# A change to a kernel

A Trainium2 kernel in raw Bass. Each change is traced through the code before it is run; then its result is given, and at the end why.

## The inputs

From the reference program:

~~~python
kernel_name = 'mk_macaron_d1_jaxref_r8_ae5a44'
~~~

The reference program's inputs, by name, type and shape:

~~~text
L0_attn_x: float32 [1, 2048, 128]
L0_attn_W_DQ: float32 [64, 8]
L0_attn_W_UQ: float32 [8, 64]
L0_attn_W_DKV: float32 [128, 8]
L0_attn_W_UKV: float32 [16, 128]
L0_attn_W_QR: float32 [64, 8]
L0_attn_W_KR: float32 [64, 8]
L0_attn_W_O: float32 [8, 8]
L0_attn_q_norm_w: float32 [8]
L0_attn_k_norm_w: float32 [8]
L0_ffn_wqkv: float32 [2, 128, 1536]
L0_ffn_q_scale: float32 [2, 64]
L0_ffn_k_scale: float32 [2, 64]
L0_ffn_wo: float32 [2, 512, 128]
L0_ffn_ln_g: float32 [2, 128]
L0_ffn_ln_b: float32 [2, 128]
L0_ffn_w1: float32 [2, 128, 682]
L0_ffn_b1: float32 [2, 682]
L0_ffn_w2: float32 [2, 341, 128]
L0_ffn_b2: float32 [2, 128]
~~~

## The kernel

This version passes the check below. Parts that the changes do not touch are left out, as marked.

~~~python
import numpy as np
from contextlib import ExitStack
import concourse.bass as bass
from concourse import mybir
def macaron_kernel(nc: bass.Bass, I: dict, out: bass.AP):
    f32 = mybir.dt.float32
    bf16 = mybir.dt.bfloat16
    ALU = mybir.AluOpType
    ACT = mybir.ActivationFunctionType
    AX = mybir.AxisListType
    P = 128
    NTOK, DIM = I["L0_attn_x"].shape[1:]
    T = NTOK // P
    DEPTH = I["L0_ffn_wqkv"].shape[0]
    HEADS, DH, WIN = 8, 64, 64
    INNER = HEADS * DH
    PAIRS = HEADS // 2
    HID = I["L0_ffn_w2"].shape[1]
    HC = -(-HID // P)
    HT_ = HC * P
    G = 4
    NG = T // G
    MH, HD = 16, 8
    MG = MH // 4
    VW = 16
    LN_EPS = 1e-5
    RMS_EPS = 1.1920929e-07
    MSCALE = HD ** -0.5
    with ExitStack() as ctx:
        def sb(name, shape, dt=f32):
            return ctx.enter_context(nc.sbuf_tensor(name, shape, dt))
        def sem(name):
            return ctx.enter_context(nc.semaphore(name))
# ... lines 34 to 38 left out
        s_ssum = sem("ssum")
        s_qk_scaled = sem("qk_scaled")
        s_rope_terms = sem("rope_terms")
        s_x_T = sem("x_T")
        s_attn_add = sem("attn_add")
        s_h_stats = sem("h_stats")
        s_h_norm = sem("h_norm")
        s_ff_out = sem("ff_out")
        s_mla_free = sem("mla_free")
        s_m_ms = sem("m_ms")
        s_qk_T = sem("qk_T")
        s_score = sem("score")
        s_kz0 = sem("kz0")
        s_score_max = sem("score_max")
        s_prob_T = sem("prob_T")
        s_h_T = sem("h_T")
        s_pv = sem("pv")
# ... lines 56 to 69 left out
        s_proj = sem("proj")
        s_p_exp = sem("p_exp")
        s_p_norm = sem("p_norm")
        s_qk_sq = sem("qk_sq")
        s_qk_rnorm = sem("qk_rnorm")
        s_rope_sum = sem("rope_sum")
# ... lines 76 to 81 left out
        s_x_in = sem("x_in")
# ... lines 83 to 91 left out
        s_o_ev0 = sem("o_ev0")
        s_o_ev1 = sem("o_ev1")
        s_qk = sem("qk")
        s_v = sem("v")
        s_q_Tev = sem("q_Tev")
        s_k_Tev = sem("k_Tev")
        s_prob_Tev = sem("prob_Tev")
        s_v_ev = sem("v_ev")
        s_x_copy = sem("x_copy")
# ... lines 101 to 129 left out
        xa = [sb("xa0", [P, T + 1, DIM]), sb("xa1", [P, T + 1, DIM])]
        wqkv = sb("wqkv", [P, DEPTH, 3 * INNER])
        wo = sb("wo", [P, DEPTH, PAIRS, DIM])
# ... lines 133 to 139 left out
        ident = sb("ident", [P, P])
# ... lines 141 to 149 left out
        banks = ctx.enter_context(nc.psum_tensor("banks", [P, 8, 512], f32))
        psum = [banks[:, i, :] for i in range(8)]
        psA = [0, 1]
        BM, BC = 2, 3
        psB = [4, 6]
        ARENA = 38400
        arena = sb("arena", [P, ARENA])
        at = [0]
        def view(shape, dt=f32):
            n = int(np.prod(shape[1:])) * (4 if dt == f32 else 2) // 4
            v = arena[:, at[0]:at[0] + n]
            at[0] += n
            assert at[0] <= ARENA
            if dt != f32:
                v = v.bitcast(dt)
            names = "abcdef"[:len(shape) - 1]
            if len(shape) > 2:
                v = v.rearrange(f"p ({' '.join(names)}) -> p {' '.join(names)}", **{c: s for c, s in zip(names, shape[1:])})
            return v
        rot = view([P, T, 2, 2, DH])
        rts = view([P, T, 2, 2, DH])
        xs = view([P, 2, DIM])
        hT = view([P, 2, P + 1])
        sqb = view([P, 2 * INNER])
        ss = view([P, 2, 16])
        rn = view([P, 2, 16])
        ra = view([P, 2 * INNER])
        rb = view([P, 2 * INNER])
        qk = view([P, 2 * INNER])
        va = view([P, 2, INNER])
        vm = view([P, 2, INNER])
# ... lines 181 to 187 left out
        oT = view([P, 2, PAIRS, P])
# ... lines 189 to 211 left out
        SW = MH * HD
# ... lines 213 to 230 left out
        NL = 2 * DEPTH
        QS = ((0, 1, 5), (2, 3), (6,))
        KS = ((3, 5, 6), (1, 2), (0,))
        MS = 4
        NKZ = []
        for L in range(NL):
            NKZ.append((NKZ[-1] if NKZ else 0) + 1 + 2 * (L % DEPTH == 0))
        NQ = NTOK // 512
        CH = [(g, q) for g in range(MG) for q in (range(NQ) if g % 2 == 0 else reversed(range(NQ)))]
        A_PER_S, M_LAG, C_LAG = 2, 6, 3
# ... lines 241 to 263 left out
        def emit(ev):
            sched.append(ev)
            for d in due:
                d[0] -= 1
            while due and due[0][0] <= 0:
                sched.append(due.pop(0)[1])
            if ev[0] == "P":
                due.append([M_LAG, ("M", ev[1])])
# ... lines 272 to 288 left out
        def _(sp):
            x_v = I["L0_attn_x"].rearrange("b (t p) d -> p (b t) d", p=P)
            for h in range(2):
                sp.dma_start(xm[:, h * T // 2:(h + 1) * T // 2, :], x_v[:, h * T // 2:(h + 1) * T // 2, :]).then_inc(s_x_in, 16)
            sp.dma_start(ident[:], I["c_ident"]).then_inc(s_const_in, 16)
            sp.dma_start(shift[:], I["c_shift"]).then_inc(s_const_in, 16)
            sp.dma_start(mask_in, I["c_masks"]).then_inc(s_const_in, 16)
            sp.dma_start(bdm, I["c_bdmask"]).then_inc(s_const_in, 16)
            sp.dma_start(wqkv[:], I["L0_ffn_wqkv"].rearrange("l k n -> k l n")).then_inc(s_const_in, 16)
            for l in range(DEPTH):
                sp.dma_start(wo[:, l], I["L0_ffn_wo"][l].rearrange("(c k) n -> k c n", k=P)).then_inc(s_const_in, 16)
            for f in range(2):
                if f:
                    sp.wait_ge(s_mla_done, 1)
                sp.dma_start(rot[:], I["c_rot"]).then_inc(s_rot_in, 16)
            sp.wait_ge(s_fin, 1)
            sp.dma_start(out.rearrange("b (t p) d -> p (b t) d", p=P), xm[:]).then_inc(s_stored, 16)
            sp.wait_ge(s_stored, 16)
        NCONST = 16 * 7
        @block.gpsimd
        def _(pool):
# ... lines 310 to 336 left out
            def ln_rstd(n):
                pool.wait_ge(s_ln_var, n)
                nc.gpsimd.tensor_tensor(rstd[:], mv[:, :, 1], nhalf[:, 0:T], ALU.pow).then_inc(s_ln_rstd, 1)
            def layer(L):
                x_in = xa[L % 2]
                pool.wait_ge(s_layer_free, L + 1)
                nc.gpsimd.memset(kring[:, :, 1, 1, :], 0.0).then_inc(s_kz0, 1)
                if L % DEPTH == 0:
                    nc.gpsimd.memset(vm[:, 0, :], 0.0).then_inc(s_kz0, 1)
                    nc.gpsimd.memset(qbd[:], 0.0).then_inc(s_kz0, 1)
                for i in range(-2, T):
                    K = T * L + i
                    if i >= 0:
                        pool.wait_ge(s_ssum, K + 1)
                        if K > 1:
                            pool.wait_ge(s_qk_scaled, K - 1)
                        nc.gpsimd.tensor_tensor(rn[:, i % 2], ss[:, i % 2], nhalf[:, 0:16], ALU.pow).then_inc(s_qk_rnorm, 1)
                        pool.wait_ge(s_rope_terms, K + 1)
                        nc.gpsimd.tensor_tensor(ra[:], ra[:], rb[:], ALU.add).then_inc(s_rope_sum, 1)
                    if i + 2 < T:
                        k = i + 2
                        if K + 1 > 0:
                            pool.wait_ge(s_x_T, K + 1)
                        nc.gpsimd.tensor_copy(xs[:, k % 2], x_in[:, k + 1, :]).then_inc(s_x_copy, 1)
                pool.wait_ge(s_attn_add, T * (L + 1))
                for i in range(-2, NG):
                    g = i + 2
                    Gk = NG * L + g
                    if g < NG:
                        if Gk > 1:
                            pool.wait_ge(s_h_norm, Gk - 1)
                        nc.gpsimd.tensor_copy(hb[:, g % 2, :, 0:DIM // 2], x_in[:, 1 + G * g:1 + G * (g + 1), 0:DIM // 2]).then_inc(s_h_left, 1)
                        pool.wait_ge(s_h_stats, Gk + 1)
                        nc.gpsimd.tensor_tensor(frs[:, g % 2], fve[:, g % 2], nhalf[:, 0:G], ALU.pow).then_inc(s_h_rstd, 1)
                    g = i
                    Gk = NG * L + g
                    if g >= 0:
                        if Gk > 1:
                            pool.wait_ge(s_ff_out, Gk - 1)
                        nc.gpsimd.tensor_tensor(xb2[:, g % 2], x_in[:, 1 + G * g:1 + G * (g + 1), :],
                                                b2[:, L % DEPTH, :].unsqueeze(1).to_broadcast([P, G, DIM]), ALU.add).then_inc(s_x_bias, 1)
            ln_rstd(1)
            for L in range(DEPTH):
# ... lines 380 to 400 left out
        def _(act):
            sc = nc.scalar
            def layer(L):
                for i in range(-1, T + 1):
                    k = i - 1
                    K, Ki, N = T * L + k, T * L + i, T * L + i + 1
                    if 0 <= i < T:
                        act.wait_ge(s_qk, Ki + 1)
                        if Ki > 0:
                            act.wait_ge(s_ssum, Ki)
                        sc.activation(sqb[:, 0:INNER], psum[0], ACT.Square)
                        sc.activation(sqb[:, INNER:], psum[1], ACT.Square).then_inc(s_qk_sq, 1)
                    if 0 <= k < T:
                        act.wait_ge(s_qk_T, K + 1)
                        if K > 0:
                            act.wait_ge(s_score, 2 * K)
                        if k == 0:
                            act.wait_ge(s_kz0, NKZ[L])
                        qsrc = psum[3].rearrange("p (c w q) -> p c w q", c=PAIRS, w=2)
                        sc.copy(qbd[0:64, :, :, 0:64], qsrc[0:64])
                        sc.copy(qbd[64:128, :, :, 64:128], qsrc[64:128]).then_inc(s_q_Tev, 1)
                        for w in range(2):
                            K2 = 2 * K + w
                            act.wait_ge(s_score_max, K2 + 1)
                            if K > 0:
                                act.wait_ge(s_prob_T, K2 - 1)
                            for p in range(PAIRS):
                                last = sc.activation(prob[:, w, p, :], psum[5 + w][:, p * P:(p + 1) * P], ACT.Exp,
                                                     bias=nm[:, w, p:p + 1], accum_out=sm[:, w, p:p + 1])
                            last.then_inc(s_p_exp, 1)
                    if i + 1 < T:
                        n = i + 1
                        act.wait_ge(s_x_T, N + 1)
                        if N > 1:
                            act.wait_ge(s_v, N - 1)
                        sc.copy(hT[0:64, n % 2, 0:P], psum[7][0:64, 0:P])
                        if n > 0:
                            act.wait_ge(s_h_T, N)
                            sc.copy(hT[64:128, n % 2, 0:1], hT[64:128, (n - 1) % 2, P:P + 1])
                        else:
                            sc.copy(hT[64:128, 0, 0:1], xa[L % 2][64:128, 0, 0:1])
                        sc.copy(hT[64:128, n % 2, 1:P + 1], psum[7][64:128, 0:P]).then_inc(s_h_T, 1)
                    if 0 <= k < T:
                        for w in range(2):
                            K2 = 2 * K + w
                            act.wait_ge(s_prob_T, K2 + 1)
                            if K > 0:
                                act.wait_ge(s_pv, K2 - 1)
                            sc.copy(pT[:, w].rearrange("p a b -> p (a b)"), psum[5 + w]).then_inc(s_prob_Tev, 1)
                        act.wait_ge(s_pv, 2 * K + 2)
                        if K > 1:
                            act.wait_ge(s_proj, K - 1)
                        osrc = psum[4].rearrange("p (c q) -> p c q", c=PAIRS)
                        sc.copy(oT[0:64, k % 2, :, 64:128], osrc[0:64, :, 0:64])
                        sc.copy(oT[64:128, k % 2, :, 64:128], osrc[64:128, :, 64:128]).then_inc(s_o_ev1, 1)
                    if 0 <= i < T:
                        act.wait_ge(s_v, Ki + 1)
                        if Ki > 0:
                            act.wait_ge(s_pv, 2 * Ki - 1)
                        if i == 0:
                            act.wait_ge(s_kz0, NKZ[L])
                        sc.copy(va[:, i % 2], psum[2])
                        sc.copy(vm[0:64, i % 2], psum[2][0:64])
                        sc.copy(vm[64:128, (i + 1) % 2], psum[2][64:128]).then_inc(s_v_ev, 1)
                def norm_ev(g):
                    Gk = NG * L + g
                    act.wait_ge(s_hn_T, Gk + 1)
                    if Gk > 1:
                        act.wait_ge(s_ff_up, HC * 2 * (Gk - 1))
                    sc.activation(hnT[:, g % 2], psum[1], ACT.Identity, bias=lb[:, L % DEPTH:L % DEPTH + 1],
                                  scale=lg[:, L % DEPTH:L % DEPTH + 1]).then_inc(s_hn_Tev, 1)
                for i in range(-2, NG):
                    g = i + 2
                    Gk = NG * L + g
                    if g < NG:
                        act.wait_ge(s_h_shift, Gk + 1)
                        if Gk > 1:
                            act.wait_ge(s_h_norm, Gk - 1)
                        sc.copy(hb[:, g % 2, :, DIM // 2:], psum[0][:, 0:G * 64].rearrange("p (t d) -> p t d", t=G)).then_inc(s_h_right, 1)
                    g = i
                    Gk = NG * L + g
# ... lines 482 to 490 left out
            def bd_maps():
                act.wait_ge(s_bd_u, 1)
                sc.copy(bdu, psum[6][:, 0:P]).then_inc(s_bd_uev, 1)
            act.wait_ge(s_all_in, 1)
            bd_maps()
# ... lines 496 to 498 left out
            def project_ev(g):
                act.wait_ge(s_m_yT, g + 1)
                if g > 1:
                    act.wait_ge(s_m_proj, g - 1)
                sc.copy(yT[:, g % 2], psum[0]).then_inc(s_m_yTev, 1)
                act.wait_ge(s_m_proj, g + 1)
                if g > 0:
                    act.wait_ge(s_m_ms, g)
                sc.activation(msq[:], banks[:, 4:8, 0:2 * SW], ACT.Square).then_inc(s_m_sq, 1)
                sc.copy(vv[:, G * g:G * (g + 1), :, 0:HD], banks[:, 4:8, 3 * SW:].rearrange("p t (h d) -> p t h d", h=MH)).then_inc(s_m_vev, 1)
                act.wait_ge(s_m_ms, g + 1)
                if g > 0:
                    act.wait_ge(s_m_rms, g)
                sc.activation(msd[:], mss[:], ACT.Sqrt).then_inc(s_m_sd, 1)
            def stack_copies(g):
                q, k = (stk[:, a].rearrange("p t h s d -> p (t h) s d") for a in range(2))
                act.wait_ge(s_m_part, 3 * g + 1)
                sc.copy(q[:, :, 0:2, :], q[:, :, 5:6, :].to_broadcast([P, G * MH, 2, HD]))
                sc.copy(k[:, :, 3:7:3, :], k[:, :, 5:6, :].to_broadcast([P, G * MH, 2, HD]))
                act.wait_ge(s_m_part, 3 * g + 2)
                sc.copy(q[:, :, 3, :], q[:, :, 2, :])
                sc.copy(k[:, :, 1, :], k[:, :, 2, :])
                act.wait_ge(s_m_part, 3 * g + 3)
                sc.copy(q[:, :, 6, :], nb[:, 0].rearrange("p t (h d) -> p (t h) d", h=MH))
                sc.copy(k[:, :, 0, :], nb[:, 1].rearrange("p t (h d) -> p (t h) d", h=MH)).then_inc(s_m_stk, 1)
            def q_stack_ev(g):
                for t in range(G):
                    k = G * g + t
                    act.wait_ge(s_m_QT, k + 1)
                    sc.copy(qst[:, :, k * P:(k + 1) * P], psum[1].bitcast(bf16).rearrange("p (c t) -> p c t", c=MH // 2)).then_inc(s_m_qst, 1)
# ... lines 529 to 536 left out
            for ev, n in sched:
# ... lines 538 to 552 left out
                elif ev == "C":
                    act.wait_ge(s_b_pv, v_last[n] + 1)
                    if n > 0:
                        act.wait_ge(s_c_T, n)
                    sc.copy(cT[:], psum[BC]).then_inc(s_c_ev, 1)
            for L in range(DEPTH, NL):
                layer(L)
        @block.vector
        def _(dve):
            ve = nc.vector
            own = [0]
            def link(ins):
                own[0] += 1
                ins.then_inc(s_dve_link, 1)
                dve.wait_ge(s_dve_link, own[0])
            def layer_norm(n, dst):
# ... lines 569 to 573 left out
                link(last)
                ve.tensor_scalar(mv[:, :, 1], mv[:, :, 1], LN_EPS, None, ALU.add).then_inc(s_ln_var, 1)
                dve.wait_ge(s_ln_var, n)
                dve.wait_ge(s_ln_rstd, n)
# ... lines 578 to 581 left out
            def layer(L):
# ... lines 583 to 592 left out
                dve.wait_ge(s_layer_free, L + 1)
                def rope(i, a):
                    src = psum[a].rearrange("p (h d) -> p h d", h=HEADS)
                    o1 = ra[:, a * INNER:(a + 1) * INNER].rearrange("p (h d) -> p h d", h=HEADS)
                    o2 = rb[:, a * INNER:(a + 1) * INNER].rearrange("p (h d) -> p h d", h=HEADS)
                    tc, ts = (rts[:, i, f, a, :].unsqueeze(1).to_broadcast([P, HEADS, DH]) for f in range(2))
                    ve.tensor_tensor(o1, src, tc, ALU.mult)
                    ve.tensor_tensor(o2[:, :, 0:32], src[:, :, 32:64], ts[:, :, 0:32], ALU.mult)
                    return ve.tensor_tensor(o2[:, :, 32:64], src[:, :, 0:32], ts[:, :, 32:64], ALU.mult)
                for i in range(0, T + 2):
                    k = i - 1
                    K, Ki = T * L + k, T * L + i
                    if 0 <= k < T:
                        dve.wait_ge(s_qk_T, K + 1)
                        if K > 0:
                            dve.wait_ge(s_score, 2 * K)
                        if k == 0:
                            dve.wait_ge(s_kz0, NKZ[L])
                        ve.tensor_copy(kring[:, :, :, k % 2, :], psum[4].rearrange("p (c h q) -> p c h q", c=PAIRS, h=2)).then_inc(s_k_Tev, 1)
                    if i < T:
                        dve.wait_ge(s_qk_sq, Ki + 1)
                        if Ki > 1:
                            dve.wait_ge(s_qk_rnorm, Ki - 1)
                        link(ve.tensor_reduce(ss[:, i % 2, :], sqb[:].rearrange("p (h d) -> p h d", h=16), AX.X, ALU.add))
                        ve.tensor_scalar(ss[:, i % 2, :], ss[:, i % 2, :], 1e-24, None, ALU.max).then_inc(s_ssum, 1)
                    if 0 <= i - 2:
                        dve.wait_ge(s_proj, T * L + i - 2 + 1)
                        xt = x_in[:, i - 1, :]
                        ve.tensor_tensor(xt, psum[7][:, 0:DIM], xt, ALU.add).then_inc(s_attn_add, 1)
                    if i < T:
                        if Ki > 0:
                            dve.wait_ge(s_qk_scaled, Ki)
                        rope(i, 0)
                    if 0 <= k < T:
                        for w in range(2):
                            K2 = 2 * K + w
                            dve.wait_ge(s_score, K2 + 1)
                            if K > 0:
                                dve.wait_ge(s_p_exp, K2 - 1)
                            ve.tensor_reduce(nm[:, w, :], psum[5 + w].rearrange("p (c k) -> p c k", c=PAIRS), AX.X, ALU.max, negate=True).then_inc(s_score_max, 1)
                    if i < T:
                        rope(i, 1).then_inc(s_rope_terms, 1)
                    if 0 <= k < T:
                        for w in range(2):
                            dve.wait_ge(s_p_exp, 2 * K + w + 1)
                            link(ve.reciprocal(rs[:, w, :], sm[:, w, :]))
                            ve.tensor_tensor(prob[:, w], prob[:, w], rs[:, w, :].unsqueeze(2).to_broadcast([P, PAIRS, P]), ALU.mult).then_inc(s_p_norm, 1)
                        dve.wait_ge(s_pv, 2 * K + 1)
                        if K > 1:
                            dve.wait_ge(s_proj, K - 1)
                        src = psum[3].rearrange("p (c q) -> p c q", c=PAIRS)
                        ve.tensor_copy(oT[0:64, k % 2, :, 0:64], src[0:64, :, 0:64])
                        ve.tensor_copy(oT[64:128, k % 2, :, 0:64], src[64:128, :, 64:128]).then_inc(s_o_ev0, 1)
                    if i < T:
                        dve.wait_ge(s_rope_sum, Ki + 1)
                        dve.wait_ge(s_qk_rnorm, Ki + 1)
                        if Ki > 0:
                            dve.wait_ge(s_qk_T, Ki)
                        ve.tensor_tensor(qk[:].rearrange("p (h d) -> p h d", h=16), ra[:].rearrange("p (h d) -> p h d", h=16),
                                         rn[:, i % 2, :].unsqueeze(2).to_broadcast([P, 16, DH]), ALU.mult).then_inc(s_qk_scaled, 1)
                def stats(g):
                    Gk = NG * L + g
                    dve.wait_ge(s_h_left, Gk + 1)
                    dve.wait_ge(s_h_right, Gk + 1)
                    if Gk > 1:
                        dve.wait_ge(s_h_rstd, Gk - 1)
                    for t in range(G):
                        last = ve.bn_stats(fst[:, g % 2, t, :], hb[:, g % 2, t, :])
                    link(last)
                    for t in range(G):
                        last = ve.bn_aggr(fmv[:, g % 2, t, :], fst[:, g % 2, t, :])
                    link(last)
                    ve.tensor_scalar(fve[:, g % 2, :], fmv[:, g % 2, :, 1], LN_EPS, None, ALU.add).then_inc(s_h_stats, 1)
                def norm(g):
                    Gk = NG * L + g
                    dve.wait_ge(s_h_rstd, Gk + 1)
                    if Gk > 1:
                        dve.wait_ge(s_hn_T, Gk - 1)
                    for t in range(G):
                        last = ve.tensor_scalar(hn[:, g % 2, t, :], hb[:, g % 2, t, :], fmv[:, g % 2, t, 0:1], frs[:, g % 2, t:t + 1], ALU.subtract, ALU.mult)
                    last.then_inc(s_h_norm, 1)
                for i in range(-2, NG):
# ... lines 675 to 679 left out
                    for h in range(HC):
                        dve.wait_ge(s_ff_gelu, HC * Gk + h + 1)
                        dve.wait_ge(s_ff_up, HC * 2 * Gk + 2 * h + 2)
                        if Gk > 0:
                            dve.wait_ge(s_ff_down, Gk)
                        ve.scalar_tensor_tensor(hid[:, h], psum[3 + 2 * h], b1[:, l, h:h + 1], gl[:, h], ALU.add, ALU.mult).then_inc(s_ff_hid, 1)
                        if h == 1 and i + 2 < NG:
                            stats(i + 2)
# ... lines 688 to 690 left out
                    dve.wait_ge(s_x_bias, Gk + 1)
                    ve.tensor_tensor(x_out[:, 1 + G * i:1 + G * (i + 1), :], psum[0].rearrange("p (t d) -> p t d", t=G), xb2[:, i % 2], ALU.add).then_inc(s_ff_out, 1)
            def half_add(n):
                dve.wait_ge(s_ff_out, NG * DEPTH * n)
                last = ve.scalar_tensor_tensor(xm[:], xa[0][:, 1:, :], 0.5, xm[:], ALU.mult, ALU.add)
                return last
# ... lines 697 to 746 left out
            def parts(g):
                if g > 0:
                    dve.wait_ge(s_m_KT, G * g)
                rest = nb[:].rearrange("p a t (h d) -> p (a t h) d", h=MH)
                slots = stk[:].rearrange("p a t h s d -> p (a t h) s d")
                ve.tensor_copy(slots[:, :, 5, :], rest).then_inc(s_m_part, 1)
                dve.wait_ge(s_m_part, 3 * g + 1)
                link(ve.tensor_tensor(rest, rest, slots[:, :, 5, :], ALU.subtract))
                ve.tensor_copy(slots[:, :, 2, :], rest).then_inc(s_m_part, 1)
                dve.wait_ge(s_m_part, 3 * g + 2)
                ve.tensor_tensor(rest, rest, slots[:, :, 2, :], ALU.subtract).then_inc(s_m_part, 1)
            def k_stack_ev(g):
                dve.wait_ge(s_kz_zero, g + 1)
                for t in range(G):
                    k = G * g + t
                    dve.wait_ge(s_m_KT, k + 1)
                    src = psum[2 + t % 2].bitcast(bf16).rearrange("p (c t) -> p c t", c=MH // 2)
                    kzv = kz[:, :, k * P:(k + 1) * P].rearrange("p (c a) t -> p a c t", a=2)
                    ve.tensor_copy(kzv[0:64, 0], src[0:64])
                    ve.tensor_copy(kzv[64:128, 1], src[64:128]).then_inc(s_m_kz, 1)
# ... lines 767 to 774 left out
            for ev, n in sched:
                if ev == "A":
                    ch, k, h, c = a_units[n]
                    w = min(512, P * (k + 1) - 512 * c)
                    dve.wait_ge(s_a_score, n + 1)
                    ve.tensor_reduce(mpart[:, 4 * CH[ch][0] + h, k, c:c + 1], psum[psA[n % 2]][:, 0:w], AX.X, ALU.max).then_inc(s_a_max, 1)
                elif ev == "P":
                    g, q = CH[n]
                    dve.wait_ge(s_a_max, max(i for i, u in enumerate(a_units) if u[0] == n) + 1)
                    nx = nmx[:, n % 2]
                    link(ve.tensor_reduce(nx.rearrange("p a t c -> p c a t"), mpart[:, 4 * g:4 * g + 4, 4 * q:4 * q + 4, 0:q + 1].rearrange("p (c a) t n -> p c a t n", a=2),
# ... lines 786 to 796 left out
                elif ev == "C":
# ... lines 798 to 803 left out
                    xt = xm[:, G * q:G * (q + 1), 4 * HD * hg:4 * HD * (hg + 1)]
                    ve.tensor_tensor(xt, xt, cO[:].rearrange("p (t d) -> p t d", t=G), ALU.add).then_inc(s_c_out, 1)
            ve.memset(tick[:], 0.0).then_inc(s_mla_done, 1)
            dve.wait_ge(s_mla_done, 1)
# ... lines 808 to 812 left out
        def _(pe):
            te = nc.tensor
            def layer(L):
                l = L % DEPTH
                x_in = xa[L % 2]
                for i in range(-1, T + 2):
                    k = i - 1
                    K, Ki, N = T * L + k, T * L + i, T * L + i + 1
                    if 0 <= i < T:
                        pe.wait_ge(s_h_T, Ki + 1)
                        if Ki > 0:
                            pe.wait_ge(s_rope_terms, Ki)
                        for c in range(2):
                            last = te.matmul(psum[c], hT[:, i % 2, 0:P], wqkv[:, l, c * INNER:(c + 1) * INNER], start=True, stop=True)
                        last.then_inc(s_qk, 1)
                    if 0 <= k < T:
                        pe.wait_ge(s_qk_scaled, K + 1)
                        if K > 0:
                            pe.wait_ge(s_o_ev0, K)
                            pe.wait_ge(s_o_ev1, K)
                        for a in range(2):
                            for p in range(PAIRS):
                                last = te.transpose(psum[3 + a][:, p * P:(p + 1) * P], qk[:, a * INNER + p * P:a * INNER + (p + 1) * P], ident[:])
                        last.then_inc(s_qk_T, 1)
                    if 0 <= i - 2:
                        kk = i - 2
                        KK = T * L + kk
                        pe.wait_ge(s_o_ev0, KK + 1)
                        pe.wait_ge(s_o_ev1, KK + 1)
                        pe.wait_ge(s_h_T, T * L + min(kk + 3, T))
                        for p in range(PAIRS):
                            last = te.matmul(psum[7][:, 0:DIM], oT[:, kk % 2, p, :], wo[:, l, p, :], start=p == 0, stop=p == PAIRS - 1)
                        last.then_inc(s_proj, 1)
                    if 0 <= k < T:
                        pe.wait_ge(s_q_Tev, K + 1)
                        pe.wait_ge(s_k_Tev, K + 1)
                        u = k % 2
                        for w in range(2):
                            if K > 0:
                                pe.wait_ge(s_prob_Tev, 2 * K + w - 1)
                            mask = wmask[:, 1 if w else (2 if k == 0 else 0), :].unsqueeze(1).to_broadcast([P, PAIRS, P])
                            te.matmul(psum[5 + w], identb[:], mask, start=True, stop=False, skip_group_check=True)
                            for p in range(PAIRS):
                                flat = kring[:, p].rearrange("p h s q -> p (h s) q")
                                keys = flat[:, u:u + 3:2, :] if w else (flat[:, 0:4:3, :] if u == 0 else flat[:, 1:3, :])
                                last = te.matmul(psum[5 + w][:, p * P:(p + 1) * P], qbd[:, p, w, :], keys, start=False, stop=True, skip_group_check=True)
                            last.then_inc(s_score, 1)
                    if 0 <= i < T:
                        if Ki > 0:
                            pe.wait_ge(s_v_ev, Ki)
                        te.matmul(psum[2], hT[:, i % 2, 0:P], wqkv[:, l, 2 * INNER:3 * INNER], start=True, stop=True).then_inc(s_v, 1)
                    if i + 1 < T:
                        n = i + 1
                        pe.wait_ge(s_x_copy, N + 1)
                        if N > 0:
                            pe.wait_ge(s_h_T, N)
                        if T * L + max(n - 2, 0) > 0:
                            pe.wait_ge(s_attn_add, T * L + max(n - 2, 0))
                        te.transpose(psum[7][:, 0:P], xs[:, n % 2], ident[:]).then_inc(s_x_T, 1)
                    if 0 <= k < T:
                        for w in range(2):
                            pe.wait_ge(s_p_norm, 2 * K + w + 1)
# ... lines 875 to 877 left out
                        for w in range(2):
                            pe.wait_ge(s_prob_Tev, 2 * K + w + 1)
                            pe.wait_ge(s_v_ev, K + 1)
                            v = va[:, k % 2] if w else vm[:, k % 2]
                            for p in range(PAIRS):
                                last = te.matmul(psum[3 + w][:, p * P:(p + 1) * P], v[:, p * P:(p + 1) * P], pT[:, w, p, :], start=True, stop=True)
                            last.then_inc(s_pv, 1)
                def shift_h(g):
                    Gk = NG * L + g
                    if Gk > 2:
                        pe.wait_ge(s_ff_out, min(Gk - 2, NG * L + max(g - 2, 0)))
                    if Gk > 0:
                        pe.wait_ge(s_h_right, Gk)
                    for f in range(2):
                        last = te.matmul(psum[0][:, 0:G * 64], shift[:, f], x_in[:, 1 + G * g - f:1 + G * (g + 1) - f, 64:128], start=f == 0, stop=f == 1)
                    last.then_inc(s_h_shift, 1)
                def norm_T(g):
                    Gk = NG * L + g
                    pe.wait_ge(s_h_norm, Gk + 1)
                    if Gk > 0:
                        pe.wait_ge(s_hn_Tev, Gk)
                    for t in range(G):
                        last = te.transpose(psum[1][:, t * P:(t + 1) * P], hn[:, g % 2, t, :], ident[:])
                    last.then_inc(s_hn_T, 1)
                pe.wait_ge(s_attn_add, T * (L + 1))
                pe.wait_ge(s_rope_terms, T * (L + 1))
                pe.wait_ge(s_v_ev, T * (L + 1))
                pe.wait_ge(s_o_ev0, T * (L + 1))
                pe.wait_ge(s_o_ev1, T * (L + 1))
                shift_h(0)
                shift_h(1)
                norm_T(0)
                for g in range(NG):
                    Gk = NG * L + g
                    pe.wait_ge(s_hn_Tev, Gk + 1)
                    for h in range(HC):
                        if Gk > 0:
                            pe.wait_ge(s_ff_gelu, HC * (Gk - 1) + h + 1)
                        te.matmul(psum[2 + 2 * h], w1[:, l, HT_ + h * P:HT_ + (h + 1) * P], hnT[:, g % 2], start=True, stop=True).then_inc(s_ff_up, 1)
                        if Gk > 0:
                            pe.wait_ge(s_ff_hid, HC * (Gk - 1) + h + 1)
                        te.matmul(psum[3 + 2 * h], w1[:, l, h * P:(h + 1) * P], hnT[:, g % 2], start=True, stop=True).then_inc(s_ff_up, 1)
                    if g + 2 < NG:
                        if Gk > 0:
# ... lines 922 to 935 left out
            UQ, DQ, UK, DKV, QR, KR, UV, WO = range(8)
# ... lines 937 to 947 left out
            def project(g):
                if g > 0:
                    pe.wait_ge(s_m_yTev, g)
                for t in range(G):
                    last = te.transpose(psum[0][:, t * P:(t + 1) * P], xa[0][:, 1 + G * g + t, :], ident[:])
                last.then_inc(s_m_yT, 1)
                pe.wait_ge(s_m_yTev, g + 1)
                if g > 0:
                    pe.wait_ge(s_m_proj_used, g)
                for t in range(G):
                    last = te.matmul(psum[4 + t], yT[:, g % 2, t * P:(t + 1) * P], bd[:], start=True, stop=True)
                last.then_inc(s_m_proj, 1)
# ... lines 960 to 1052 left out
_DATA = ['L0_attn_x', 'L0_ffn_wqkv', 'L0_ffn_q_scale', 'L0_ffn_k_scale', 'L0_ffn_wo', 'L0_ffn_ln_g', 'L0_ffn_ln_b',
         'L0_ffn_w1', 'L0_ffn_b1', 'L0_ffn_w2', 'L0_ffn_b2']
def constants(ntok):
    P, DH, WIN, HEADS = 128, 64, 64, 8
    T = ntok // P
# ... lines 1058 to 1067 left out
    BIG = np.float32(-1e30)
# ... lines 1069 to 1079 left out
    sc = base[None, :].astype(np.float64) ** power[:, None].astype(np.float64)
    sc = np.concatenate([sc, sc], 1)
# ... lines 1082 to 1086 left out
def kernel(**inputs):
# ... lines 1088 to 1093 left out
    def factor(w, heads):
        w = np.tile(w, (1, heads))
        out = np.zeros((128, 128), w.dtype)
        out[:w.shape[0], :w.shape[1]] = w
        return out
    a["m_factors"] = np.stack([factor(g["W_UQ"].T, 16), factor(g["W_DQ"], 16), factor(g["W_UKV"][:8].T, 16), factor(g["W_DKV"], 16),
                               factor(g["W_QR"], 16), factor(g["W_KR"], 16), factor(g["W_UKV"][8:], 1), factor(g["W_O"].T, 16)])
    a["m_qn"] = np.tile(g["q_norm_w"], 16)
    a["m_kn"] = np.tile(g["k_norm_w"], 16)
    arrays, I = {}, {}
    for name, v in a.items():
        v = np.ascontiguousarray(v)
        arrays[name] = v
        I[name] = nc.dram_tensor(name, v.shape, mybir.dt.from_np(v.dtype), kind="ExternalInput").ap()
    out = nc.dram_tensor("out", a["L0_attn_x"].shape, mybir.dt.float32, kind="ExternalOutput").ap()
# ... lines 1109 to 1112 left out
~~~

## The check

Each version is built for the chip and then run in the instruction-level simulator with its race detector on. The run must end, and the outputs must be finite and agree with the reference within bounds. A version can fail by a data race, a semaphore race, a deadlock, NaN or inf, wrong values, a read of memory that it has not written, or a refusal by the build. The simulator fills memory that was never written with NaN and refuses most reads of bytes that still belong to an earlier tile.

## Change 1, to the kernel above

~~~diff
--- before.py
+++ after.py
@@ -46,7 +46,8 @@
         s_ff_out = sem("ff_out")
         s_mla_free = sem("mla_free")
         s_m_ms = sem("m_ms")
-        s_qk_T = sem("qk_T")
+        s_q_T = sem("q_T")
+        s_k_T = sem("k_T")
         s_score = sem("score")
         s_kz0 = sem("kz0")
         s_score_max = sem("score_max")
@@ -401,17 +402,11 @@
         def _(act):
             sc = nc.scalar
             def layer(L):
-                for i in range(-1, T + 1):
-                    k = i - 1
-                    K, Ki, N = T * L + k, T * L + i, T * L + i + 1
-                    if 0 <= i < T:
-                        act.wait_ge(s_qk, Ki + 1)
-                        if Ki > 0:
-                            act.wait_ge(s_ssum, Ki)
-                        sc.activation(sqb[:, 0:INNER], psum[0], ACT.Square)
-                        sc.activation(sqb[:, INNER:], psum[1], ACT.Square).then_inc(s_qk_sq, 1)
-                    if 0 <= k < T:
-                        act.wait_ge(s_qk_T, K + 1)
+                for k in range(-2, T):
+                    i = k + 2
+                    K, Ki = T * L + k, T * L + i
+                    if 0 <= k:
+                        act.wait_ge(s_q_T, K + 1)
                         if K > 0:
                             act.wait_ge(s_score, 2 * K)
                         if k == 0:
@@ -419,6 +414,25 @@
                         qsrc = psum[3].rearrange("p (c w q) -> p c w q", c=PAIRS, w=2)
                         sc.copy(qbd[0:64, :, :, 0:64], qsrc[0:64])
                         sc.copy(qbd[64:128, :, :, 64:128], qsrc[64:128]).then_inc(s_q_Tev, 1)
+                    if i < T:
+                        act.wait_ge(s_x_T, Ki + 1)
+                        if Ki > 1:
+                            act.wait_ge(s_v, Ki - 1)
+                        sc.copy(hT[0:64, i % 2, 0:P], psum[6][0:64, 0:P])
+                        if i > 0:
+                            act.wait_ge(s_h_T, Ki)
+                            sc.copy(hT[64:128, i % 2, 0:1], hT[64:128, (i - 1) % 2, P:P + 1])
+                        else:
+                            sc.copy(hT[64:128, 0, 0:1], xa[L % 2][64:128, 0, 0:1])
+                        sc.copy(hT[64:128, i % 2, 1:P + 1], psum[6][64:128, 0:P]).then_inc(s_h_T, 1)
+                    if 0 <= k:
+                        act.wait_ge(s_v, K + 1)
+                        if K > 0:
+                            act.wait_ge(s_pv, 2 * K - 1)
+                        sc.copy(va[:, k % 2], psum[2])
+                        sc.copy(vm[0:64, k % 2], psum[2][0:64])
+                        sc.copy(vm[64:128, (k + 1) % 2], psum[2][64:128]).then_inc(s_v_ev, 1)
+                    if 0 <= k:
                         for w in range(2):
                             K2 = 2 * K + w
                             act.wait_ge(s_score_max, K2 + 1)
@@ -428,19 +442,13 @@
                                 last = sc.activation(prob[:, w, p, :], psum[5 + w][:, p * P:(p + 1) * P], ACT.Exp,
                                                      bias=nm[:, w, p:p + 1], accum_out=sm[:, w, p:p + 1])
                             last.then_inc(s_p_exp, 1)
-                    if i + 1 < T:
-                        n = i + 1
-                        act.wait_ge(s_x_T, N + 1)
-                        if N > 1:
-                            act.wait_ge(s_v, N - 1)
-                        sc.copy(hT[0:64, n % 2, 0:P], psum[7][0:64, 0:P])
-                        if n > 0:
-                            act.wait_ge(s_h_T, N)
-                            sc.copy(hT[64:128, n % 2, 0:1], hT[64:128, (n - 1) % 2, P:P + 1])
-                        else:
-                            sc.copy(hT[64:128, 0, 0:1], xa[L % 2][64:128, 0, 0:1])
-                        sc.copy(hT[64:128, n % 2, 1:P + 1], psum[7][64:128, 0:P]).then_inc(s_h_T, 1)
-                    if 0 <= k < T:
+                    if i < T:
+                        act.wait_ge(s_qk, Ki + 1)
+                        if Ki > 0:
+                            act.wait_ge(s_ssum, Ki)
+                        sc.activation(sqb[:, 0:INNER], psum[0], ACT.Square)
+                        sc.activation(sqb[:, INNER:], psum[1], ACT.Square).then_inc(s_qk_sq, 1)
+                    if 0 <= k:
                         for w in range(2):
                             K2 = 2 * K + w
                             act.wait_ge(s_prob_T, K2 + 1)
@@ -453,15 +461,6 @@
                         osrc = psum[4].rearrange("p (c q) -> p c q", c=PAIRS)
                         sc.copy(oT[0:64, k % 2, :, 64:128], osrc[0:64, :, 0:64])
                         sc.copy(oT[64:128, k % 2, :, 64:128], osrc[64:128, :, 64:128]).then_inc(s_o_ev1, 1)
-                    if 0 <= i < T:
-                        act.wait_ge(s_v, Ki + 1)
-                        if Ki > 0:
-                            act.wait_ge(s_pv, 2 * Ki - 1)
-                        if i == 0:
-                            act.wait_ge(s_kz0, NKZ[L])
-                        sc.copy(va[:, i % 2], psum[2])
-                        sc.copy(vm[0:64, i % 2], psum[2][0:64])
-                        sc.copy(vm[64:128, (i + 1) % 2], psum[2][64:128]).then_inc(s_v_ev, 1)
                 def norm_ev(g):
                     Gk = NG * L + g
                     act.wait_ge(s_hn_T, Gk + 1)
@@ -599,30 +598,20 @@
                     ve.tensor_tensor(o1, src, tc, ALU.mult)
                     ve.tensor_tensor(o2[:, :, 0:32], src[:, :, 32:64], ts[:, :, 0:32], ALU.mult)
                     return ve.tensor_tensor(o2[:, :, 32:64], src[:, :, 0:32], ts[:, :, 32:64], ALU.mult)
-                for i in range(0, T + 2):
-                    k = i - 1
+                for k in range(-2, T + 1):
+                    i = k + 2
                     K, Ki = T * L + k, T * L + i
                     if 0 <= k < T:
-                        dve.wait_ge(s_qk_T, K + 1)
+                        dve.wait_ge(s_k_T, K + 1)
                         if K > 0:
                             dve.wait_ge(s_score, 2 * K)
                         if k == 0:
                             dve.wait_ge(s_kz0, NKZ[L])
                         ve.tensor_copy(kring[:, :, :, k % 2, :], psum[4].rearrange("p (c h q) -> p c h q", c=PAIRS, h=2)).then_inc(s_k_Tev, 1)
-                    if i < T:
-                        dve.wait_ge(s_qk_sq, Ki + 1)
-                        if Ki > 1:
-                            dve.wait_ge(s_qk_rnorm, Ki - 1)
-                        link(ve.tensor_reduce(ss[:, i % 2, :], sqb[:].rearrange("p (h d) -> p h d", h=16), AX.X, ALU.add))
-                        ve.tensor_scalar(ss[:, i % 2, :], ss[:, i % 2, :], 1e-24, None, ALU.max).then_inc(s_ssum, 1)
-                    if 0 <= i - 2:
-                        dve.wait_ge(s_proj, T * L + i - 2 + 1)
-                        xt = x_in[:, i - 1, :]
+                    if 0 <= k - 1:
+                        dve.wait_ge(s_proj, K)
+                        xt = x_in[:, k, :]
                         ve.tensor_tensor(xt, psum[7][:, 0:DIM], xt, ALU.add).then_inc(s_attn_add, 1)
-                    if i < T:
-                        if Ki > 0:
-                            dve.wait_ge(s_qk_scaled, Ki)
-                        rope(i, 0)
                     if 0 <= k < T:
                         for w in range(2):
                             K2 = 2 * K + w
@@ -630,13 +619,28 @@
                             if K > 0:
                                 dve.wait_ge(s_p_exp, K2 - 1)
                             ve.tensor_reduce(nm[:, w, :], psum[5 + w].rearrange("p (c k) -> p c k", c=PAIRS), AX.X, ALU.max, negate=True).then_inc(s_score_max, 1)
-                    if i < T:
-                        rope(i, 1).then_inc(s_rope_terms, 1)
+                    if 0 <= k + 1 < T:
+                        dve.wait_ge(s_rope_sum, K + 2)
+                        dve.wait_ge(s_qk_rnorm, K + 2)
+                        if K + 1 > 0:
+                            dve.wait_ge(s_k_T, K + 1)
+                        ve.tensor_tensor(qk[:].rearrange("p (h d) -> p h d", h=16), ra[:].rearrange("p (h d) -> p h d", h=16),
+                                         rn[:, (k + 1) % 2, :].unsqueeze(2).to_broadcast([P, 16, DH]), ALU.mult).then_inc(s_qk_scaled, 1)
                     if 0 <= k < T:
                         for w in range(2):
                             dve.wait_ge(s_p_exp, 2 * K + w + 1)
                             link(ve.reciprocal(rs[:, w, :], sm[:, w, :]))
                             ve.tensor_tensor(prob[:, w], prob[:, w], rs[:, w, :].unsqueeze(2).to_broadcast([P, PAIRS, P]), ALU.mult).then_inc(s_p_norm, 1)
+                    if i < T:
+                        dve.wait_ge(s_qk_sq, Ki + 1)
+                        if Ki > 1:
+                            dve.wait_ge(s_qk_rnorm, Ki - 1)
+                        link(ve.tensor_reduce(ss[:, i % 2, :], sqb[:].rearrange("p (h d) -> p h d", h=16), AX.X, ALU.add))
+                        ve.tensor_scalar(ss[:, i % 2, :], ss[:, i % 2, :], 1e-24, None, ALU.max).then_inc(s_ssum, 1)
+                        if Ki > 0:
+                            dve.wait_ge(s_qk_scaled, Ki)
+                        rope(i, 0)
+                    if 0 <= k < T:
                         dve.wait_ge(s_pv, 2 * K + 1)
                         if K > 1:
                             dve.wait_ge(s_proj, K - 1)
@@ -644,12 +648,7 @@
                         ve.tensor_copy(oT[0:64, k % 2, :, 0:64], src[0:64, :, 0:64])
                         ve.tensor_copy(oT[64:128, k % 2, :, 0:64], src[64:128, :, 64:128]).then_inc(s_o_ev0, 1)
                     if i < T:
-                        dve.wait_ge(s_rope_sum, Ki + 1)
-                        dve.wait_ge(s_qk_rnorm, Ki + 1)
-                        if Ki > 0:
-                            dve.wait_ge(s_qk_T, Ki)
-                        ve.tensor_tensor(qk[:].rearrange("p (h d) -> p h d", h=16), ra[:].rearrange("p (h d) -> p h d", h=16),
-                                         rn[:, i % 2, :].unsqueeze(2).to_broadcast([P, 16, DH]), ALU.mult).then_inc(s_qk_scaled, 1)
+                        rope(i, 1).then_inc(s_rope_terms, 1)
                 def stats(g):
                     Gk = NG * L + g
                     dve.wait_ge(s_h_left, Gk + 1)
@@ -815,33 +814,35 @@
             def layer(L):
                 l = L % DEPTH
                 x_in = xa[L % 2]
-                for i in range(-1, T + 2):
-                    k = i - 1
-                    K, Ki, N = T * L + k, T * L + i, T * L + i + 1
-                    if 0 <= i < T:
-                        pe.wait_ge(s_h_T, Ki + 1)
-                        if Ki > 0:
-                            pe.wait_ge(s_rope_terms, Ki)
-                        for c in range(2):
-                            last = te.matmul(psum[c], hT[:, i % 2, 0:P], wqkv[:, l, c * INNER:(c + 1) * INNER], start=True, stop=True)
-                        last.then_inc(s_qk, 1)
+                for k in range(-2, T + 1):
+                    i = k + 2
+                    K, Ki = T * L + k, T * L + i
                     if 0 <= k < T:
                         pe.wait_ge(s_qk_scaled, K + 1)
                         if K > 0:
                             pe.wait_ge(s_o_ev0, K)
+                        for p in range(PAIRS):
+                            last = te.transpose(psum[3][:, p * P:(p + 1) * P], qk[:, p * P:(p + 1) * P], ident[:])
+                        last.then_inc(s_q_T, 1)
+                        if K > 0:
                             pe.wait_ge(s_o_ev1, K)
-                        for a in range(2):
-                            for p in range(PAIRS):
-                                last = te.transpose(psum[3 + a][:, p * P:(p + 1) * P], qk[:, a * INNER + p * P:a * INNER + (p + 1) * P], ident[:])
-                        last.then_inc(s_qk_T, 1)
-                    if 0 <= i - 2:
-                        kk = i - 2
-                        KK = T * L + kk
-                        pe.wait_ge(s_o_ev0, KK + 1)
-                        pe.wait_ge(s_o_ev1, KK + 1)
-                        pe.wait_ge(s_h_T, T * L + min(kk + 3, T))
                         for p in range(PAIRS):
-                            last = te.matmul(psum[7][:, 0:DIM], oT[:, kk % 2, p, :], wo[:, l, p, :], start=p == 0, stop=p == PAIRS - 1)
+                            last = te.transpose(psum[4][:, p * P:(p + 1) * P], qk[:, INNER + p * P:INNER + (p + 1) * P], ident[:])
+                        last.then_inc(s_k_T, 1)
+                    if i < T:
+                        pe.wait_ge(s_x_copy, Ki + 1)
+                        if Ki > 0:
+                            pe.wait_ge(s_h_T, Ki)
+                        if K > 0:
+                            pe.wait_ge(s_prob_Tev, 2 * K)
+                        te.transpose(psum[6][:, 0:P], xs[:, i % 2], ident[:]).then_inc(s_x_T, 1)
+                    if 0 <= k - 1:
+                        pe.wait_ge(s_o_ev0, K)
+                        pe.wait_ge(s_o_ev1, K)
+                        if K > 1:
+                            pe.wait_ge(s_attn_add, K - 1)
+                        for p in range(PAIRS):
+                            last = te.matmul(psum[7][:, 0:DIM], oT[:, (k - 1) % 2, p, :], wo[:, l, p, :], start=p == 0, stop=p == PAIRS - 1)
                         last.then_inc(s_proj, 1)
                     if 0 <= k < T:
                         pe.wait_ge(s_q_Tev, K + 1)
@@ -850,6 +851,8 @@
                         for w in range(2):
                             if K > 0:
                                 pe.wait_ge(s_prob_Tev, 2 * K + w - 1)
+                            if w and i < T:
+                                pe.wait_ge(s_h_T, Ki + 1)
                             mask = wmask[:, 1 if w else (2 if k == 0 else 0), :].unsqueeze(1).to_broadcast([P, PAIRS, P])
                             te.matmul(psum[5 + w], identb[:], mask, start=True, stop=False, skip_group_check=True)
                             for p in range(PAIRS):
@@ -857,18 +860,17 @@
                                 keys = flat[:, u:u + 3:2, :] if w else (flat[:, 0:4:3, :] if u == 0 else flat[:, 1:3, :])
                                 last = te.matmul(psum[5 + w][:, p * P:(p + 1) * P], qbd[:, p, w, :], keys, start=False, stop=True, skip_group_check=True)
                             last.then_inc(s_score, 1)
-                    if 0 <= i < T:
+                    if 0 <= k + 1 < T:
+                        if K + 1 > 0:
+                            pe.wait_ge(s_v_ev, K + 1)
+                        te.matmul(psum[2], hT[:, (k + 1) % 2, 0:P], wqkv[:, l, 2 * INNER:3 * INNER], start=True, stop=True).then_inc(s_v, 1)
+                    if i < T:
+                        pe.wait_ge(s_h_T, Ki + 1)
                         if Ki > 0:
-                            pe.wait_ge(s_v_ev, Ki)
-                        te.matmul(psum[2], hT[:, i % 2, 0:P], wqkv[:, l, 2 * INNER:3 * INNER], start=True, stop=True).then_inc(s_v, 1)
-                    if i + 1 < T:
-                        n = i + 1
-                        pe.wait_ge(s_x_copy, N + 1)
-                        if N > 0:
-                            pe.wait_ge(s_h_T, N)
-                        if T * L + max(n - 2, 0) > 0:
-                            pe.wait_ge(s_attn_add, T * L + max(n - 2, 0))
-                        te.transpose(psum[7][:, 0:P], xs[:, n % 2], ident[:]).then_inc(s_x_T, 1)
+                            pe.wait_ge(s_rope_terms, Ki)
+                        for c in range(2):
+                            last = te.matmul(psum[c], hT[:, i % 2, 0:P], wqkv[:, l, c * INNER:(c + 1) * INNER], start=True, stop=True)
+                        last.then_inc(s_qk, 1)
                     if 0 <= k < T:
                         for w in range(2):
                             pe.wait_ge(s_p_norm, 2 * K + w + 1)
~~~

### Trace

1. Hunks, in diff order.
   - Semaphores: `s_qk_T` is split into `s_q_T` and `s_k_T`.
   - ACT: loop k = -2..T-1 with i = k+2. Order is q evacuation(k), hT(i) now from psum[6], v evacuation(k), Exp(k), Square(i), pT(k), o_ev1(k). The separate kz0 wait before the v evacuation goes.
   - DVE: loop k = -2..T. Order is k evacuation(k), attn_add(k-1), score max(k), qk scale(k+1), prob norm(k), sums(i) and rope(i,0), o_ev0(k), rope(i,1).
   - PE: loop k = -2..T. Order is qT(k) to bank 3, kT(k) to bank 4, xT(i) to bank 6, proj(k-1) to bank 7, score(k) to banks 5 and 6, V(k+1) to bank 2, QK(i) to banks 0 and 1, probT(k), PV(k).
   - Pool is unchanged.

2. Names. The printed uses of `s_qk_T` (act, dve twice, pe) are all replaced. The left-out lines of `layer` might hold another use; that cannot be seen. One more semaphore is created, and nothing grows in SBUF.

3. Split transposes. PE does qT after `pe.wait_ge(s_o_ev0, K)` and kT after `pe.wait_ge(s_o_ev1, K)`. PV(k-1) w=0 sat in bank 3 and is read by DVE's o_ev0; w=1 sat in bank 4 and is read by ACT's o_ev1. Each bank gets its own reader's wait. Is `qk` overwritten too early? Scale(k+1) waits `s_k_T` K+1. Both transposes read qk, but the kT group comes last, and the Trainium skill's TensorE page has matmuls completing in program order, so that count covers qT as well.

4. Bank 6 is now shared by xT, score w=1 and probT w=1. In trip k = 3, L = 0: xT(5) waits `s_x_copy` 6, `s_h_T` 5 and `s_prob_Tev` 6. Six prob evacuations mean tiles 0..2 with both w, so pT(2) w=1 has left bank 6. DVE's score max and ACT's Exp on tile 2 precede probT(2) through p_norm. Then score(3) w=1 has `if w and i < T: pe.wait_ge(s_h_T, Ki + 1)`, value 6, so hT(5) is out. The bank is used by one engine at a time. At k = T-2 there is no xT, hence no wait needed. The mask matmul has start=True, so bits left by the transpose are cleared before the scores accumulate.

5. Bank 6 at a layer start. With L = 1, k = -2, K = T-2 and `s_prob_Tev` 2(T-2) misses the last two tiles. Does that matter? PE passed `pe.wait_ge(s_o_ev1, T * (L + 1))` before the previous FFN; ACT increments that after the last pT. If HC is 3, FFN puts its gelu input in psum[6] and DVE's input in psum[7]. DVE waits `s_ff_gelu` before `s_ff_hid`, then does `s_ff_out`; x_copy for the new layer reads those sums after `s_layer_free`. The increment of s_layer_free is left out, but x_in needs it already. So the FFN reads of bank 6 come before xT(0).

6. Bank 6 at the very start: `sc.copy(bdu, psum[6][:, 0:P])` runs on ACT before its layers. PE's side is in left-out lines; its use of bdu as an operand would need `s_bd_uev`, but the line is not visible.

7. Bank 7: proj(k-1) waits `s_attn_add` K-1. At k = 2, L = 0 this is 1, the add of proj(0). At k = 1, K = 1 no wait is needed, because bank 7 has had no projection yet. At k = T the wait is T-1, met by DVE trip T-1. DVE's `s_proj` K at k = T is T. xT no longer uses this bank, so the old h_T wait at proj has lost its purpose.

8. hT slots. hT(i) overwrites slot i%2, last read by V(i-2) = V(k). `s_v` Ki-1 = K+1 counts V(k), issued in PE trip k-1; QK(k) came earlier. The carried column waits `s_h_T` Ki. V(k+1) reads hT(k+1), which PE already waited for at QK(k+1), one trip before. For k = -1, V(0) follows QK(0) of trip -2.

9. v evacuation(k) writes va[k%2], vm[0:64,k%2], vm[64:128,(k+1)%2]. The last is read by PV(k-1) w=0, count 2K-1, exactly the wait. PV(k-2) w=1 is count 2K-2, below it. Is the removed kz0 wait missed? At k = 0 the same ACT queue has already waited `act.wait_ge(s_kz0, NKZ[L])` before the q evacuation, so the zeroed vm is ordered first.

10. ra, rb, sums. Scale(k+1) waits `s_rope_sum` K+2, that is tile k+1. rope(k+2,0) then waits `s_qk_scaled` Ki = K+2, the scale just issued in the same DVE trip. Pool is finished with rb by that rope_sum. Square(i) waits `s_ssum` Ki, so sqb is free; sums(i) waits `s_qk_rnorm` Ki-1, freeing slot i%2. rn slot reuse has Pool's `s_qk_scaled` K-1.

11. Banks 0 and 1: QK(i) waits `s_rope_terms` Ki. DVE's rope follows `s_qk_sq`, so ACT's Square and DVE do not meet in one bank.

12. Deadlock at the start, L = 0. Pool copies x(0). PE trip -2 does xT(0), then waits h_T 1. ACT trip -2 evacuates it. PE does QK(0), ACT Square(0), DVE sums(0), rope(0). Pool copies x(1) after xT(0); PE trip -1 does xT(1), V(0), and QK(1) after rope_terms 1. DVE trip -1 scales tile 0 once Pool's rope_sum 1 is there, then handles sums(1) and rope(1). Trip 0: Pool's x(2) follows rope_sum(0) and `s_x_T` 2.

13. Deadlock in a middle trip k. PE's qT needs scale(k) from DVE trip k-1, and o_ev0(k-1), which DVE issues after sums(k+1). Those need Square(k+1), from QK(k+1), which PE issued in trip k-1 ahead of probT(k-1). xT(k+2) needs x_copy(k+2), behind rope_sum(k); rope_terms(k) ended DVE trip k-2. PE's V(k+1) waits v_ev K+1; ACT reaches that after hT(k+2), which needs only xT(k+2) and V(k). ACT's Square(k+2) needs QK(k+2), preceding probT on PE. DVE's prob norm(k) is preceded by scale(k+1), needing Pool's tile k+1, whose rope ended in DVE trip k-1. No edge goes forward.

14. The end. PE's FFN entry still waits attn_add, rope_terms, v_ev, o_ev0 and o_ev1 at T(L+1). ACT ends at k = T-1, with all T of v_ev and o_ev1; DVE's trip T supplies the last add. Counts agree.

15. Weighing. No fault was found. The riskiest new access is xT(i) in bank 6 between prob tiles, closed by `pe.wait_ge(s_prob_Tev, 2 * K)` and, on the other side, `pe.wait_ge(s_h_T, Ki + 1)` before score w=1. The remaining doubt lies in left-out uses of bank 6 at start-up. The forecast is that the version passes.

Verdict before the run: it passes the check (chance of passing: 88 in 100).

### Result

The version passed the check.

## Why change 1 passed

A near version failed with a data race:

~~~text
PsumBankConflict: PSUM bank conflict (core 0): Activation READ(banks) and the earlier PE WRITE(banks) both use PSUM bank 7, partitions 0-31, and nothing orders them: the earlier instruction is PE instruction #63 and engine Activation is only synchronized with PE instructions through #59.
Prior Instruction I-9999 :  PE Matmult out=[dt.float32@banks_set+3584:[[4096, 128], [1, 128]]] in=[dt.float32@wo_set+384:[[1024, 128], [1, 128]], dt.float32@arena_set+19418:[[38400, 128], [1, 128]]] start_tensor_calc=False stop_tensor_calc=True tile_size=(128, 128) tile_position=(0, 0)  update:S[proj]++1
[cut]
~~~

From that version to this one:

~~~diff
--- before.py
+++ after.py
@@ -415,4 +415,16 @@
                         sc.copy(qbd[0:64, :, :, 0:64], qsrc[0:64])
                         sc.copy(qbd[64:128, :, :, 64:128], qsrc[64:128]).then_inc(s_q_Tev, 1)
+                    if i < T:
+                        act.wait_ge(s_x_T, Ki + 1)
+                        if Ki > 1:
+                            act.wait_ge(s_v, Ki - 1)
+                        sc.copy(hT[0:64, i % 2, 0:P], psum[6][0:64, 0:P])
+                        if i > 0:
+                            act.wait_ge(s_h_T, Ki)
+                            sc.copy(hT[64:128, i % 2, 0:1], hT[64:128, (i - 1) % 2, P:P + 1])
+                        else:
+                            sc.copy(hT[64:128, 0, 0:1], xa[L % 2][64:128, 0, 0:1])
+                        sc.copy(hT[64:128, i % 2, 1:P + 1], psum[6][64:128, 0:P]).then_inc(s_h_T, 1)
+                    if 0 <= k:
                         act.wait_ge(s_v, K + 1)
                         if K > 0:
@@ -421,15 +433,4 @@
                         sc.copy(vm[0:64, k % 2], psum[2][0:64])
                         sc.copy(vm[64:128, (k + 1) % 2], psum[2][64:128]).then_inc(s_v_ev, 1)
-                    if i < T:
-                        act.wait_ge(s_x_T, Ki + 1)
-                        if Ki > 1:
-                            act.wait_ge(s_v, Ki - 1)
-                        sc.copy(hT[0:64, i % 2, 0:P], psum[7][0:64, P:2 * P])
-                        if i > 0:
-                            act.wait_ge(s_h_T, Ki)
-                            sc.copy(hT[64:128, i % 2, 0:1], hT[64:128, (i - 1) % 2, P:P + 1])
-                        else:
-                            sc.copy(hT[64:128, 0, 0:1], xa[L % 2][64:128, 0, 0:1])
-                        sc.copy(hT[64:128, i % 2, 1:P + 1], psum[7][64:128, P:2 * P]).then_inc(s_h_T, 1)
                     if 0 <= k:
                         for w in range(2):
@@ -833,5 +834,7 @@
                         if Ki > 0:
                             pe.wait_ge(s_h_T, Ki)
-                        te.transpose(psum[7][:, P:2 * P], xs[:, i % 2], ident[:]).then_inc(s_x_T, 1)
+                        if K > 0:
+                            pe.wait_ge(s_prob_Tev, 2 * K)
+                        te.transpose(psum[6][:, 0:P], xs[:, i % 2], ident[:]).then_inc(s_x_T, 1)
                     if 0 <= k - 1:
                         pe.wait_ge(s_o_ev0, K)
@@ -849,4 +852,6 @@
                             if K > 0:
                                 pe.wait_ge(s_prob_Tev, 2 * K + w - 1)
+                            if w and i < T:
+                                pe.wait_ge(s_h_T, Ki + 1)
                             mask = wmask[:, 1 if w else (2 if k == 0 else 0), :].unsqueeze(1).to_broadcast([P, PAIRS, P])
                             te.matmul(psum[5 + w], identb[:], mask, start=True, stop=False, skip_group_check=True)
~~~

The easiest place to break is the bank that receives xT(i). PE issues xT and, right behind it, proj(k-1) into `psum[7][:, 0:DIM]`. In the near version xT went to `psum[7][:, P:2 * P]`, and proj waited only for `s_o_ev0`, `s_o_ev1` and `s_attn_add`, never for ACT's copies of xT. The message names the pair: the PE matmul at banks_set+3584 (7*512) with `wo`, #63, against an Activation read of bank 7, with ACT synchronized through #59. Four projection matmuls end at #63, so #59 is likely xT, covered by `s_x_T`.

The passing version moves xT to `psum[6][:, 0:P]`, whose other users in this loop are probabilities and scores. `pe.wait_ge(s_prob_Tev, 2 * K)` puts xT behind tile k-1's evacuation, and `if w and i < T: pe.wait_ge(s_h_T, Ki + 1)` puts score w=1 behind ACT's hT copies. Bank 7 is then left to proj and DVE's add in this loop, ordered by `s_proj` and `s_attn_add`.

The deciding rule: disjoint columns do not help. The message goes by bank and partitions, and the Trainium skill's PSUM page says two engines collide per bank and quadrant even at disjoint columns. Neither version was run on a chip.

The trace in hindsight. Step 4 decided it, with both waits that guard bank 6, and step 7 saw that xT had left bank 7. Step 12 is false twice. "Pool copies x(1) after xT(0)": at i = -1, K + 1 is 0, so Pool waits for nothing and uses the other slot. "`s_x_T` 2" for x(2): at i = 0 the wait is K + 1 = 1. Neither changes the deadlock finding.

Step 2's unseen uses of the old name, step 5's `s_layer_free`, and step 6's start-up use of bank 6 rested on left-out lines or a guess. The pass shows only that none of them made a fault in the simulator.

To carry over. When a transpose's PSUM output moves to another bank in a reordered pipeline, list every engine's uses of that bank in one trip and find a wait between each neighbouring pair on different engines; separate columns of the bank do not replace the wait.
